# A change to a kernel

A Trainium2 kernel in Tile. Each change is traced through the code before it is run; then its result is given, and at the end why.

## The inputs

From the reference program:

~~~python
kernel_name = 'mk_conv_attn_hybrid_d2_conv_nhwc256_362c03'
~~~

The reference program's inputs, by name, type and shape:

~~~text
x: float32 [1, 64, 64, 256]
L0_conv_W1: float32 [256, 256, 1, 1]
L0_conv_W3: float32 [256, 256, 3, 3]
L0_conv_W5: float32 [256, 256, 5, 5]
L0_conv_Wdw: float32 [768, 1, 3, 3]
L0_conv_Wproj: float32 [256, 256, 1, 1]
L0_conv_temperature: float32 [8, 1, 1]
L1_attn_in_proj_w: float32 [2, 1024, 256]
L1_attn_conv_w: float32 [2, 512, 4]
L1_attn_conv_b: float32 [2, 512]
L1_attn_x_proj_w: float32 [2, 48, 512]
L1_attn_dt_proj_w: float32 [2, 512, 16]
L1_attn_dt_proj_b: float32 [2, 512]
L1_attn_A_log: float32 [2, 512, 16]
L1_attn_Dp: float32 [2, 512]
L1_attn_out_proj_w: float32 [2, 256, 512]
L1_attn_ln_g: float32 [256]
L1_attn_ln_b: float32 [256]
L1_attn_w1: float32 [512, 256]
L1_attn_b1: float32 [512]
L1_attn_w2: float32 [256, 512]
L1_attn_b2: float32 [256]
L1_ffn_Wr: float32 [256, 8]
L1_ffn_br: float32 [8]
L1_ffn_W1: float32 [8, 256, 512]
L1_ffn_b1: float32 [8, 512]
L1_ffn_W2: float32 [8, 512, 256]
L1_ffn_b2: float32 [8, 256]
L1_ffn_gamma: float32 [256]
L1_ffn_beta: float32 [256]
~~~

## The kernel

This version passes the check below. Parts that the changes do not touch are left out, as marked.

~~~python
from contextlib import ExitStack
import concourse.bass as bass
import concourse.tile as tile
from concourse import mybir
from concourse._compat import with_exitstack
from concourse.masks import make_identity
FP = mybir.dt.float32
BF = mybir.dt.bfloat16
I32 = mybir.dt.int32
U32 = mybir.dt.uint32
AF = mybir.ActivationFunctionType
ALU = mybir.AluOpType
AX = mybir.AxisListType
PSUM = bass.MemoryType.PSUM
DRAM = bass.MemoryType.DRAM
P = 128
H = W = 64
NT = H * W
C = 256
CT = C // P
N = 512
NCH = NT // N
NB = NT // P
ROWS = N // W
# ... lines 25 to 28 left out
ET = DI // P
DS = 16
DR = 16
# ... lines 32 to 46 left out
def step(gen, n=1):
    for _ in range(n):
        if gen is None or next(gen, StopIteration) is StopIteration:
            return False
    return True
def drain(gen):
    while step(gen):
        pass
class Ctx:
    def __init__(self, tc, pool, rows, small, gmat):
# ... lines 57 to 63 left out
        self.ident = pool.tile([P, P], FP, name="ident")
# ... lines 65 to 76 left out
def layer_norm(cx, pool, new_psum, src, dst, mul=None, rest=0):
    nc = cx.nc
    ps = new_psum()
    for t in range(CT):
        nc.tensor.matmul(ps, cx.mean_mat, src[:, t, :], start=t == 0, stop=t == CT - 1)
    yield
    xc = pool.tile([P, CT, N], FP, name="ln_xc", tag="ln_xc", bufs=1)
    nc.vector.tensor_tensor(xc, src, ps[:, None, :].to_broadcast([P, CT, N]), ALU.subtract)
    yield
    nc.scalar.activation(dst, xc, AF.Square)
    yield
    ps = new_psum()
    for t in range(CT):
        nc.tensor.matmul(ps, cx.mean_mat, dst[:, t, :], start=t == 0, stop=t == CT - 1)
    yield
    rstd = pool.tile([P, N], FP, name="ln_rstd", tag="ln_rstd", bufs=1)
    nc.scalar.activation(rstd[0:1, :], ps[0:1, :], AF.Identity, bias=cx.eps[0:1, :])
    row = cx.rows.tile([1, N], FP, name="ln_row", tag="ln_row", bufs=2)
    nc.sync.dma_start(out=row, in_=rstd[0:1, :])
    few = pool.tile([P, N // P], FP, name="ln_few", tag="ln_few", bufs=1)
    nc.sync.dma_start(out=few, in_=row.rearrange("o (p j) -> (o p) j", p=P))
    for _ in range(1 + rest):
        yield
    nc.gpsimd.tensor_tensor(few, few, cx.minus_half, ALU.pow)
    inv = cx.rows.tile([1, N], FP, name="ln_inv", tag="ln_inv", bufs=2)
    nc.sync.dma_start(out=inv.rearrange("o (p j) -> (o p) j", p=P), in_=few)
    nc.sync.dma_start(out=rstd, in_=inv.to_broadcast([P, N]))
    for _ in range(1 + rest):
# ... lines 105 to 140 stand in the diff
        heads = one.tile([P, 32], FP, name="heads")
        pick = one.tile([P, P], FP, name="pick")
        nc.vector.tensor_reduce(
            pick.rearrange("p (a b) -> p a b", b=32)[:, :, 0:1], cx.ident.rearrange("p (a b) -> p a b", b=32),
            AX.X, ALU.add,
        )
        nc.vector.tensor_copy(
# ... lines 148 to 159 stand in the diff
        KS = {"k": 3, "v": 5}
# ... lines 161 to 185 stand in the diff
            if kind == "v":
                plus(y, w[1], w[3])
                plus(x, x, w[4])
# ... lines 189 to 194 stand in the diff
                if kind == "k":
                    madd(x, w_[2], 4.0, w_[0])
# ... lines 197 to 283 stand in the diff
                while at["load"] < min(at["job"] + 3, len(jobs)):
                    (kind, half, t), i = jobs[at["load"]]
                    if kind != "q":
                        if (kind, t) not in ready:
                            break
                        u = us[at["load"]] = up.tile([P, 5, C], FP, name="u", tag="u")
                        outer = {0: 0, PTS[kind][-1]: KS[kind] - 1}
                        nc.sync.dma_start(
                            out=u[:, 0 : KS[kind], :],
                            in_=RAW[kind][t, outer[i]] if i in outer else UD[kind][t][i - 1],
                        )
                    at["load"] += 1
                n = at["job"]
                (kind, half, t), i = jobs[n]
                if n - at["used"] >= depth or n >= at["load"] or (kind != "q" and (kind, half, i) not in V):
# ... lines 299 to 309 stand in the diff
                    for dy in range(k):
                        for ci in range(CT):
                            nc.tensor.matmul(
                                rows4(ps), u[:, dy, P * ci : P * ci + P], v[:, dy : dy + HR, ci, :],
                                start=dy + ci == 0, stop=dy == k - 1 and ci == CT - 1,
                            )
# ... lines 316 to 329 stand in the diff
                nc.scalar.copy(c, two)
                plus(a, rows4(one_), rows4(c))
                plus(b, rows4(one_), rows4(c), ALU.subtract)
            f = ((-0.25, -0.5, -1.0, -2.0),) if kind == "k" else (
# ... lines 334 to 415 stand in the diff
            nc.vector.tensor_tensor(dm, dm, dm, ALU.mult)
            nc.vector.tensor_tensor(dm, dm, mv[:, :, 1], ALU.add)
# ... lines 418 to 515 stand in the diff
        qp = ctx.enter_context(tc.tile_pool(name="b_q", bufs=2))
        ep = ctx.enter_context(tc.tile_pool(name="b_e", bufs=10))
        sp = ctx.enter_context(tc.tile_pool(name="b_s", bufs=6))
        sm = ctx.enter_context(tc.tile_pool(name="b_sm", bufs=2))
        op = ctx.enter_context(tc.tile_pool(name="b_o", bufs=2))
        tl = ctx.enter_context(tc.tile_pool(name="b_tl", bufs=1))
        psc = ctx.enter_context(tc.tile_pool(name="b_psc", bufs=3, space=PSUM))
        pav = ctx.enter_context(tc.tile_pool(name="b_pav", bufs=1, space=PSUM))
        wpj = one.tile([P, CT, C], FP, name="wpj")
# ... lines 525 to 533 stand in the diff
        def load_q(c):
            q_t = qp.tile([P, CT, N], FP, name="q", tag="q")
            for t in range(CT):
                nc.sync.dma_start(out=q_t[:, t, :], in_=qd[t][:, N * c : N * c + N])
            return q_t
        def project(c, oT):
            xr = tl.tile([P, CT, N], FP, name="xr", tag="xr")
            nc.sync.dma_start(out=xr, in_=xT[:, N * c : N * c + N].rearrange("(t p) n -> p t n", p=P))
            yield
            ps = pair()
            for co in range(CT):
                for t in range(CT):
                    nc.tensor.matmul(
                        ps[:, co, :], wpj[:, t, P * co : P * co + P], oT[:, t, :],
# ... lines 548 to 551 left out
            nc.vector.tensor_tensor(x1, xr, ps, ALU.add)
            nc.sync.dma_start(out=x1d[c], in_=x1)
            yield
            u = tl.tile([P, CT, N], FP, name="u", tag="u")
            yield from layer_norm(cx, tl, lambda: pair()[:, 0, :], x1, u)
            nc.sync.dma_start(out=ud[c], in_=u)
            yield
        def add(xs, ys):
            out = []
            for x, y in zip(xs, ys):
                out.append(sp.tile([P, 2, N], FP, name="s", tag="s"))
                nc.vector.tensor_tensor(out[-1], x, y, ALU.add)
            return out
        def weigh(g, kb, es):
# ... lines 566 to 571 left out
            if kb == NB - 1:
                g.o = sm.tile([P, N], FP, name="o", tag="o")
                nc.scalar.copy(g.o, g.av)
        def sum_up(g, kb, ss):
# ... lines 576 to 579 left out
                    g.den[32 * h : 32 * h + 32, :], ones, ss[h // 2][:, h % 2, :],
                    start=kb == 3, stop=kb == NB - 1,
                )
            if kb == NB - 1:
                rs = sm.tile([P, N], FP, name="rs", tag="rs")
                nc.vector.reciprocal(rs, g.den)
                nc.vector.tensor_tensor(g.oT[:, g.t, :], g.o, rs, ALU.mult)
# ... lines 587 to 593 stand in the diff
                q_next = load_q(c + 1)
            oT = op.tile([P, CT, N], FP, name="oT", tag="oT")
            for t in range(CT):
                g, four = Group(t, oT), []
                for kb in range(NB):
                    ps = [pair(), pair()]
                    for h in range(4):
                        r = slice(32 * h, 32 * h + 32)
                        nc.tensor.matmul(
                            ps[h // 2][:, h % 2, :], kS[r, t, P * kb : P * kb + P], q_t[r, t, :],
# ... lines 604 to 606 left out
                    for i in range(2):
                        e = ep.tile([P, 2, N], FP, name="e", tag="e")
                        nc.scalar.activation(e, ps[i], AF.Exp)
                        es.append(e)
                    if last is not None:
                        weigh(*last)
                    if kb == 0:
                        g.av = pav.tile([P, N], FP, name="av", tag="av")
                    if due is not None and kb % 4 == 2:
                        sum_up(*due)
                        if kb == 2 and t == 0:
                            queue.append(project(c - 1, due[0].oT))
                    last = (g, kb, es)
                    four.append(es)
                    if len(four) == 2:
                        first = add(*four)
                    elif len(four) == 4:
                        second = add(*four[2:])
                        for x, y in zip(first, second):
                            nc.vector.tensor_tensor(x, x, y, ALU.add)
                        due, four = (g, kb, first), []
# ... lines 628 to 631 left out
        for task in queue + [project(NCH - 1, due[0].oT)]:
            drain(task)
def general_attention_phase(cx, xT, wproj, over, qs, qd, kd, vd, md, x1d, ud):
    nc, tc = cx.nc, cx.tc
    with tc.tile_pool(name="g_q", bufs=2) as pool:
# ... lines 637 to 641 left out
    with ExitStack() as ctx:
        one = ctx.enter_context(tc.tile_pool(name="g_one", bufs=1))
# ... lines 644 to 646 left out
        tl = ctx.enter_context(tc.tile_pool(name="g_tl", bufs=1))
        psc = ctx.enter_context(tc.tile_pool(name="g_psc", bufs=2, space=PSUM))
        pav = ctx.enter_context(tc.tile_pool(name="g_pav", bufs=2, space=PSUM))
        pmx = ctx.enter_context(tc.tile_pool(name="g_pmx", bufs=1, space=PSUM))
# ... lines 651 to 710 left out
        def project(c):
            xr = tl.tile([P, CT, N], FP, name="xr", tag="xr")
# ... lines 713 to 727 left out
            yield from layer_norm(cx, tl, lambda: pmx.tile([P, 2, N], FP, name="mx", tag="mx")[:, 0, :], x1, u)
# ... lines 729 to 740 left out
        drain(maxima(0))
        behind = None
        for p in range(4):
# ... lines 744 to 747 left out
            for c in range(NCH):
# ... lines 749 to 758 left out
                last = None
                for kb in range(NB):
# ... lines 761 to 769 left out
                    last = (kb, e)
# ... lines 771 to 779 left out
                if p == 3:
                    drain(behind)
                    behind = project(c)
            drain(behind)
def mamba_phase(cx, w_in, w_x, w_dt, w_out, w1, w2, x1d, ud, bcd, dtd, x2d, u2d, usum):
    nc, tc = cx.nc, cx.tc
    with ExitStack() as ctx:
        one = ctx.enter_context(tc.tile_pool(name="c_one", bufs=1))
        pr = ctx.enter_context(tc.tile_pool(name="c_pr", bufs=2))
        sp = ctx.enter_context(tc.tile_pool(name="c_sp", bufs=1))
# ... lines 790 to 793 left out
        tl = ctx.enter_context(tc.tile_pool(name="c_tl", bufs=1))
        pda = ctx.enter_context(tc.tile_pool(name="c_pda", bufs=2, space=PSUM))
        py = ctx.enter_context(tc.tile_pool(name="c_py", bufs=1, space=PSUM))
        pmm = ctx.enter_context(tc.tile_pool(name="c_pmm", bufs=2, space=PSUM))
        ptl = ctx.enter_context(tc.tile_pool(name="c_ptl", bufs=1, space=PSUM))
        win, wx, wout, aneg, halo, state, taps = [], [], [], [], [], [], []
        for d in range(2):
# ... lines 801 to 817 left out
            tp = one.tile([P, ET * 4, P], FP, name=f"taps{d}")
# ... lines 819 to 868 left out
        def prepare(i):
# ... lines 870 to 905 left out
            at = 0 if d else DR
# ... lines 907 to 947 left out
        def load_bc(i):
            tiles = []
# ... lines 950 to 957 left out
        def load_dt(i, e, j):
            tiles = []
# ... lines 960 to 1027 left out
        slots = [
            (i, e, k, j) for i in range(2 * NCH) for e in range(ET) for k in range(SQ) for j in (0, 2)
        ]
        SPS = ET * SQ * 2
        gots, bcs, dts, m_of, das, us, ys, hs = {}, {}, {}, {}, {}, {}, {}, {}
# ... lines 1033 to 1061 left out
        def sum_states(n):
            i, e, k, _ = slots[n]
# ... lines 1064 to 1081 left out
        with tc.manual_schedule(engines=ORDERED):
            load_u(0)
            drain(prepare(0))
# ... lines 1085 to 1091 left out
            for n, (i, e, k, j) in enumerate(slots):
                at = n % SPS
# ... lines 1094 to 1098 left out
                if nxt[0] < 2 * NCH:
                    if (k, j) == (SQ - 2, 0):
                        if e == ET - 1:
                            drain(prep)
# ... lines 1103 to 1122 left out
            drain(output(2 * NCH - 1))
            for t in tails:
                drain(t)
            drain(tail(NCH - 1))
def expert_phase(cx, experts, x2d, u2d, usum, outT):
    nc, tc = cx.nc, cx.tc
    with ExitStack() as ctx:
        one = ctx.enter_context(tc.tile_pool(name="d_one", bufs=1))
        io = ctx.enter_context(tc.tile_pool(name="d_io", bufs=3))
        hp = ctx.enter_context(tc.tile_pool(name="d_h", bufs=2))
        tl = ctx.enter_context(tc.tile_pool(name="d_tl", bufs=2))
        pmm = ctx.enter_context(tc.tile_pool(name="d_pmm", bufs=4, space=PSUM))
        po = ctx.enter_context(tc.tile_pool(name="d_po", bufs=2, space=PSUM))
        pln = ctx.enter_context(tc.tile_pool(name="d_pln", bufs=2, space=PSUM))
# ... lines 1137 to 1140 left out
        ps = pln.tile([P, N], FP, name="ln", tag="ln")
# ... lines 1142 to 1189 left out
        for k in range(2):
            row = one.tile([P, 1], U32, name=f"row{k}")
# ... lines 1192 to 1214 left out
        def finish(c, r, x):
            o = io.tile([P, CT, N], FP, name="o", tag="o")
            yield from layer_norm(cx, tl, lambda: pln.tile([P, N], FP, name="ln", tag="ln"), r, o)
# ... lines 1218 to 1225 left out
        for c in range(NCH):
# ... lines 1227 to 1249 left out
            drain(behind)
            behind = finish(c, r, x)
        drain(behind)
# ... lines 1253 to 1256 left out
):
    const = ctx.enter_context(tc.tile_pool(name="const", bufs=1))
    dram = ctx.enter_context(tc.tile_pool(name="dram", bufs=1, space=DRAM))
    nc = tc.nc
    cx = Ctx(tc, const, dram, small, gmat)
    usum = const.tile([P, CT, NCH], FP, name="usum")
    def scratch(n, shape, nm):
        return [dram.tile(shape, FP, name=f"{nm}{i}") for i in range(n)]
    qd = scratch(CT, [P, NT], "qd")
    kd = scratch(CT, [P, NT], "kd")
    qg = scratch(CT, [P, NT], "qg")
    md = scratch(4, [64, P], "md")
    x1d = scratch(NCH, [P, CT, N], "x1d")
    ud = scratch(NCH, [P, CT, N], "ud")
    bcd, dtd = scratch(2 * NCH, [2 * DS, N], "bcd"), scratch(4 * NCH, [ET, 32, 4, N], "dtd")
    x2d = scratch(NCH, [P, CT, N], "x2d")
    u2d = scratch(NCH, [P, CT, N], "u2d")
    vd = scratch(CT, [P, NB, P], "vd")
    uk = [scratch(4, [P, 3, C], f"uk{co}") for co in range(CT)]
    uv = [scratch(6, [P, 5, C], f"uv{co}") for co in range(CT)]
    x1g, ug, x2g, u2g, bcg, dtg = (
        scratch(NCH, [P, CT, N], "x1g"), scratch(NCH, [P, CT, N], "ug"), scratch(NCH, [P, CT, N], "x2g"),
        scratch(NCH, [P, CT, N], "u2g"), scratch(2 * NCH, [2 * DS, N], "bcg"),
        scratch(4 * NCH, [ET, 32, 4, N], "dtg"),
    )
    temp = const.tile([P, CT], FP, name="temp")
    nc.vector.tensor_scalar(temp, cx.col("temp", 0, CT), SAFE, -SAFE, ALU.min, ALU.max)
    over = const.tile([P, CT], FP, name="over")
    nc.vector.tensor_scalar(over, cx.col("temp", 0, CT), -1.0, None, ALU.mult)
    nc.vector.tensor_tensor(over, over, cx.col("temp", 0, CT), ALU.max)
    nc.vector.tensor_scalar(over, over, 1.0 / SAFE, 1.0, ALU.mult, ALU.max)
    hot = const.tile([P, NE], FP, name="hot")
    nc.vector.tensor_scalar(hot, cx.col("heads", 0, NE), -1.0, None, ALU.mult)
    nc.vector.tensor_tensor(hot, hot, cx.col("heads", 0, NE), ALU.max)
    hottest = const.tile([P, 1], FP, name="hottest")
# ... lines 1292 to 1301 stand in the diff
        general_attention_phase(cx, xT, wproj, over, qd, qg, kd, vd, md, x1g, ug)
        mamba_phase(cx, w_in, w_x, w_dt, w_out, w_m1, w_m2, x1g, ug, bcg, dtg, x2g, u2g, usum)
        expert_phase(cx, experts, x2g, u2g, usum, outT)
def _layout(i):
    import numpy as np
    def chan(a):
        a = a.reshape(-1, P, *a.shape[1:])
# ... lines 1309 to 1315 left out
    def conv_w(w):
        k = w.shape[-1]
        return w.reshape(CT, P, CT, P, k, k).transpose(0, 5, 3, 4, 2, 1).reshape(CT, k, P, k, C)
# ... lines 1319 to 1323 left out
    fields = {
        "wdw": chan(i["L0_conv_Wdw"].reshape(3 * C, 9)),
        "temp": chan(np.repeat(i["L0_conv_temperature"].reshape(-1), 32)),
        "lng": chan(i[a + "ln_g"]), "lnb": chan(i[a + "ln_b"]), "b1": chan(i[a + "b1"]), "b2": chan(i[a + "b2"]),
        "wr": chan(i[f + "Wr"]), "gamma": chan(i[f + "gamma"]), "beta": chan(i[f + "beta"]),
        "br": np.repeat(i[f + "br"][None, :], P, axis=0),
        "heads": np.repeat(i["L0_conv_temperature"].reshape(1, -1), P, axis=0),
# ... lines 1331 to 1375 left out
~~~

## The check

Each version is built for the chip and then run in the instruction-level simulator with its race detector on. The run must end, and the outputs must be finite and agree with the reference within bounds. A version can fail by a data race, a semaphore race, a deadlock, NaN or inf, wrong values, a read of memory that it has not written, or a refusal by the build. The simulator fills memory that was never written with NaN and refuses most reads of bytes that still belong to an earlier tile. Tile gives a tile its slot at its first write; tiles of one tag take their slots in the order in which the code first writes them, while other ready work may be reordered; a deadlock over slots is found when the kernel is built.

## Change 1, to the kernel above

~~~diff
--- before.py
+++ after.py
@@ -105,36 +105,36 @@
         yield
     (mul or nc.vector).tensor_tensor(dst, xc, rstd[:, None, :].to_broadcast([P, CT, N]), ALU.mult)
     yield
-def conv_phase(cx, xT, w1, w3, w5, temp, qd, kd, vd, uk, uv, kS):
+def conv_phase(cx, xT, w1, w3, w5, temp, qd, kd, vd, uk, uv):
     nc, tc = cx.nc, cx.tc
     HR = 32
     LAG = 24
     TX = W // 4
     with ExitStack() as ctx:
         one = ctx.enter_context(tc.tile_pool(name="a_one", bufs=1))
-        vp = ctx.enter_context(tc.tile_pool(name="a_v", bufs=1))
         up = ctx.enter_context(tc.tile_pool(name="a_u", bufs=3))
+        rp = ctx.enter_context(tc.tile_pool(name="a_r", bufs=1))
         tp = ctx.enter_context(tc.tile_pool(name="a_t", bufs=6))
         accp = ctx.enter_context(tc.tile_pool(name="a_acc", bufs=2))
         pcv = ctx.enter_context(tc.tile_pool(name="a_pcv", bufs=5, space=PSUM))
         pms = ctx.enter_context(tc.tile_pool(name="a_pms", bufs=3, space=PSUM))
-        xs = [kS[:, t, :].rearrange("p (h w) -> p h w", w=W) for t in range(CT)]
+        place = [one.tile([P, 36 * CT * TX], FP, name=f"v{i}") for i in range(9)]
         for t in range(CT):
-            for half in range(2):
+            for b in range(4):
                 nc.sync.dma_start(
-                    out=kS[:, t, 2048 * half : 2048 * half + 2048],
-                    in_=xT[P * t : P * t + P, 2048 * half : 2048 * half + 2048],
-                )
-        xpad = one.tile([P, H + 4, CT, W + 4], FP, name="xpad")
+                    out=place[4 * t + b][:, 0 : 16 * W], in_=xT[P * t : P * t + P, 16 * W * b : 16 * W * (b + 1)]
+                )
+        xpad = one.tile([P, H + 4, CT, 4, TX + 1], FP, name="xpad")
         nc.gpsimd.memset(xpad[:, 0:2], 0.0)
         nc.gpsimd.memset(xpad[:, H + 2 : H + 4], 0.0)
-        nc.gpsimd.memset(xpad[:, 2 : H + 2, :, 0:2], 0.0)
-        nc.gpsimd.memset(xpad[:, 2 : H + 2, :, W + 2 : W + 4], 0.0)
-        pad = one.tile([P, HR + 10, W + 2], FP, name="pad")
-        nc.gpsimd.memset(pad[:, :, 0], 0.0)
-        nc.gpsimd.memset(pad[:, :, W + 1], 0.0)
-        nc.gpsimd.memset(pad[:, HR + 9, :], 0.0)
-        edges = {k: one.tile([P, 9, W], FP, name=f"edge{i}") for i, k in enumerate((0, 1, "q"))}
+        nc.gpsimd.memset(xpad[:, 2 : H + 2, :, 0:2, 0], 0.0)
+        nc.gpsimd.memset(xpad[:, 2 : H + 2, :, 2:4, TX], 0.0)
+        pads = [one.tile([P, HR + 10, 6, TX], FP, name=f"pad{i}") for i in range(2)]
+        for pad in pads:
+            nc.gpsimd.memset(pad[:, :, 0, 0], 0.0)
+            nc.gpsimd.memset(pad[:, :, 5, TX - 1], 0.0)
+        edges = {k: one.tile([P, 9, 6, TX], FP, name=f"edge{i}") for i, k in enumerate((0, 1, "q"))}
+        out_t = one.tile([P, 4 * N], FP, name="out_t")
         wq = one.tile([P, CT, C], FP, name="wq")
         for t in range(CT):
             nc.sync.dma_start(out=wq[:, t, :], in_=w1[t, 0, :, 0, :])
@@ -148,12 +148,29 @@
             heads.rearrange("p (a b) -> p a b", b=8),
             pick.rearrange("p (a b) -> p a b", b=32)[:, :, 0:1].to_broadcast([P, 4, 8]),
         )
+        first_of = one.tile([P, 32], FP, name="first_of")
+        nc.vector.memset(first_of, 0.0)
+        for h in range(4):
+            nc.vector.memset(first_of[:, 8 * h : 8 * h + 1], 1.0)
         rep = one.tile([P, 4], FP, name="rep")
         for h in range(4):
             nc.vector.tensor_reduce(
                 rep[:, h : h + 1], cx.ident.rearrange("p (j a) -> p a j", a=32)[:, 8 * h, :], AX.X, ALU.add
             )
         nc.vector.tensor_copy(pick.rearrange("p (a b) -> p a b", b=32), rep[:, :, None].to_broadcast([P, 4, 32]))
+        pick_q = []
+        for t in range(CT):
+            x = tp.tile([P, 4, 32], FP, name="px", tag="t")
+            nc.vector.tensor_scalar(
+                x, heads[:, None, :].to_broadcast([P, 4, 32]), temp[:, t : t + 1], None, ALU.mult
+            )
+            y = one.tile([P, 4, 32], FP, name=f"px{t}")
+            nc.vector.tensor_tensor(y, x, first_of[:, None, :].to_broadcast([P, 4, 32]), ALU.mult)
+            ps = pms.tile([P, N], FP, name="ps", tag="ps")
+            nc.tensor.transpose(ps[:, 0:P], y.rearrange("p a b -> p (a b)"), cx.ident)
+            pq = one.tile([P, P], FP, name=f"pick_q{t}")
+            nc.vector.tensor_copy(pq, ps[:, 0:P])
+            pick_q.append(pq)
         wdw = one.tile([P, 54], FP, name="wdw_s")
         for kind, f in ((0, 1.0), (1, -1.0 / 6.0), (2, -2.0 / 9.0)):
             nc.vector.tensor_scalar(wdw[:, 18 * kind : 18 * kind + 18], cx.col("wdw", 18 * kind, 18), f, None, ALU.mult)
@@ -161,25 +178,23 @@
         PTS = {"k": (1, 2, 3, 4, 0, 5), "v": (1, 2, 3, 4, 5, 6, 0, 7)}
         RAW = {"k": w3, "v": w5}
         UD = {"k": uk, "v": uv}
-        def scratch():
-            return vp.tile([P, CT * 36 * TX * 2], FP, name="w", tag="w")
         def madd(out, x, f, y):
             nc.vector.scalar_tensor_tensor(out, x, f, y, ALU.mult, ALU.add)
         def plus(out, x, y, op=ALU.add):
             nc.vector.tensor_tensor(out, x, y, op)
-        def load_raw(kind, co, dy, tag):
+        def load_raw(kind, co, dy, pool=rp, tag="wr"):
             n = KS[kind]
-            r = vp.tile([P, 5, C], FP, name="wr", tag=tag)
-            nc.sync.dma_start(out=r[:, 0:n, :], in_=RAW[kind][co, :, :, dy, :].rearrange("x p c -> p x c"))
+            r = pool.tile([P, 5, C], FP, name="wr", tag=tag)
+            nc.gpsimd.dma_start(out=r[:, 0:n, :], in_=RAW[kind][co, :, :, dy, :].rearrange("x p c -> p x c"))
             return r
         def weights(kind, co, dy, r):
-            s = scratch()
-            x, y = s[:, 0:C], s[:, C : 2 * C]
+            s = tp.tile([P, 2, C], FP, name="wx", tag="t")
+            x, y = s[:, 0, :], s[:, 1, :]
             w = [r[:, i, :] for i in range(KS[kind])]
             def pair(i):
                 o = tp.tile([P, 2, C], FP, name="wo", tag="t")
                 return o, lambda: [
-                    nc.sync.dma_start(out=UD[kind][co][i + v - 1][:, dy, :], in_=o[:, v, :]) for v in range(2)
+                    nc.gpsimd.dma_start(out=UD[kind][co][i + v - 1][:, dy, :], in_=o[:, v, :]) for v in range(2)
                 ]
             o, store = pair(1)
             plus(x, w[0], w[2])
@@ -189,6 +204,7 @@
             plus(o[:, 0, :], x, y if kind == "v" else w[1])
             plus(o[:, 1, :], x, y if kind == "v" else w[1], ALU.subtract)
             store()
+            yield
             for i in (3, 5) if kind == "v" else (3,):
                 o, store = pair(i)
                 w_ = w if i == 3 else w[::-1]
@@ -197,87 +213,101 @@
                     odd = w_[1]
                 else:
                     madd(x, w_[4], 4.0, w_[2])
-                    madd(y, w_[3] if i == 3 else w_[3], 4.0, w_[1])
+                    madd(y, w_[3], 4.0, w_[1])
                     madd(x, x, 4.0, w_[0])
                     odd = y
                 madd(o[:, 0, :], odd, 2.0, x)
                 madd(o[:, 1, :], odd, -2.0, x)
                 store()
-        V = {}
-        def tiles(kind, half, *pts):
-            n = HR + KS[kind] - 1
-            out = []
-            for i in pts:
-                v = V[kind, half, i] = vp.tile([P, 36, CT, TX], FP, name=f"v{i}", tag=f"v{i}")
-                out.append(v[:, 0:n].rearrange("p r t j -> p (r t) j"))
-            return out
+                yield
+        V, free = {}, list(range(9))
         def inputs(kind, half):
             n = HR + KS[kind] - 1
             o = 3 - KS[kind] // 2 - 1
-            xr = xpad[:, HR * half + o : HR * half + o + n].rearrange("p r t w -> p (r t) w")
-            d = [xr[:, :, o + i : o + i + 4 * TX - 3 : 4] for i in range(8 if kind == "v" else 6)]
-            def temps():
-                s = scratch().rearrange("p (e n) -> p e n", e=2)[:, :, 0 : CT * n * TX]
-                return [s[:, e, :].rearrange("p (r j) -> p r j", j=TX) for e in range(2)]
-            e, f = temps()
-            a, b = tiles(kind, half, 1, 2)
+            xr = xpad[:, HR * half + o : HR * half + o + n].rearrange("p r t s e -> p (r t) s e")
+            d = []
+            for i in range(8 if kind == "v" else 6):
+                c = i if kind == "v" else i + 1
+                d.append(xr[:, :, c % 4, c // 4 : c // 4 + TX])
+            def at_place(i):
+                return place[i][:, 0 : n * CT * TX].rearrange("p (r j) -> p r j", j=TX)
+            def stand(i, s):
+                V[kind, half, i] = place[s].rearrange("p (r t j) -> p r t j", t=CT, j=TX)
+                where[kind, half, i] = s
+            for a in range(1, 7 if kind == "v" else 5, 2):
+                while len(free) < 3:
+                    yield False
+                pe, pf, pa = free[:3]
+                del free[:3]
+                e, f, x = at_place(pe), at_place(pf), at_place(pa)
+                if a == 1 and kind == "v":
+                    plus(e, d[2], d[6])
+                    plus(f, d[1], d[5])
+                    yield True
+                    madd(e, d[4], -4.25, e)
+                    madd(f, d[3], -4.25, f)
+                elif a == 1:
+                    madd(e, d[2], -4.0, d[4])
+                    madd(f, d[1], -4.0, d[3])
+                elif a == 3 and kind == "v":
+                    madd(e, d[6], 4.0, d[2])
+                    madd(f, d[5], 4.0, d[1])
+                    yield True
+                    madd(e, d[4], -5.0, e)
+                    madd(f, d[3], -5.0, f)
+                elif a == 3:
+                    plus(e, d[4], d[2], ALU.subtract)
+                    plus(f, d[3], d[1], ALU.subtract)
+                else:
+                    madd(e, d[2], 4.0, d[6])
+                    madd(f, d[1], 4.0, d[5])
+                    yield True
+                    madd(e, d[4], -5.0, e)
+                    madd(f, d[3], -5.0, f)
+                yield True
+                if a == 1:
+                    plus(x, e, f)
+                    plus(f, e, f, ALU.subtract)
+                elif a == 3:
+                    madd(x, f, 2.0, e)
+                    madd(f, f, -2.0, e)
+                else:
+                    madd(x, e, 2.0, f)
+                    nc.vector.scalar_tensor_tensor(f, e, 2.0, f, ALU.mult, ALU.subtract)
+                free.append(pe)
+                stand(a, pa)
+                stand(a + 1, pf)
+                yield True
+            while len(free) < 2:
+                yield False
+            pe, pf = free[:2]
+            del free[:2]
+            e, f = at_place(pe), at_place(pf)
             if kind == "v":
-                plus(e, d[2], d[6])
-                plus(f, d[1], d[5])
-                madd(e, d[4], -4.25, e)
-                madd(f, d[3], -4.25, f)
-            else:
-                madd(e, d[2], -4.0, d[4])
-                madd(f, d[1], -4.0, d[3])
-            plus(a, e, f)
-            plus(b, e, f, ALU.subtract)
-            yield
-            e, f = temps()
-            a, b = tiles(kind, half, 3, 4)
-            if kind == "v":
-                madd(e, d[6], 4.0, d[2])
-                madd(f, d[5], 4.0, d[1])
-                madd(e, d[4], -5.0, e)
-                madd(f, d[3], -5.0, f)
-            else:
-                plus(e, d[4], d[2], ALU.subtract)
-                plus(f, d[3], d[1], ALU.subtract)
-            madd(a, f, 2.0, e)
-            madd(b, f, -2.0, e)
-            yield
-            if kind == "v":
-                e, f = temps()
-                a, b = tiles(kind, half, 5, 6)
-                madd(e, d[2], 4.0, d[6])
-                madd(f, d[1], 4.0, d[5])
-                madd(e, d[4], -5.0, e)
-                madd(f, d[3], -5.0, f)
-                madd(a, e, 2.0, f)
-                nc.vector.scalar_tensor_tensor(b, e, 2.0, f, ALU.mult, ALU.subtract)
-                yield
-                e, f = temps()
-                a, b = tiles(kind, half, 0, 7)
                 plus(e, d[2], d[4], ALU.subtract)
                 plus(f, d[3], d[5], ALU.subtract)
+                yield True
                 madd(e, e, 5.25, d[6])
                 madd(f, f, 5.25, d[7])
-                plus(a, e, d[0], ALU.subtract)
-                plus(b, f, d[1], ALU.subtract)
+                yield True
+                plus(e, e, d[0], ALU.subtract)
+                plus(f, f, d[1], ALU.subtract)
             else:
-                e, f = temps()
-                a, b = tiles(kind, half, 0, 5)
                 madd(e, d[0], 4.0, d[4])
                 madd(f, d[1], 4.0, d[5])
-                madd(a, d[2], -5.0, e)
-                madd(b, d[3], -5.0, f)
-            yield
+                yield True
+                madd(e, d[2], -5.0, e)
+                madd(f, d[3], -5.0, f)
+            stand(0, pe)
+            stand(PTS[kind][-1], pf)
+            yield True
         units = [("k", h, t) for h in range(2) for t in range(CT)]
         for i in range(4):
             units += [("q", i % 2, i // 2), ("v", i // 2, i % 2)]
         jobs = [
             (u, i) for u in units for i in (range(4) if u[0] == "q" else PTS[u[0]])
         ]
-        ready, us, ms = set(), {}, {}
+        ready, us, ms, where = set(), {}, {}, {}
         at = {"load": 0, "job": 0, "used": 0}
         def feed(depth=4):
             while at["job"] < len(jobs):
@@ -299,11 +329,11 @@
                     return
                 ps = ms[n] = pcv.tile([P, N], FP, name="cv", tag="cv")
                 if kind == "q":
-                    r = 2 + HR * half + ROWS * i
+                    r, s = 2 + HR * half + 16 * (i // 2), 2 - 2 * (i % 2)
                     for ci in range(CT):
                         nc.tensor.matmul(
-                            ps.rearrange("p (h w) -> p h w", w=W), wq[:, t, P * ci : P * ci + P],
-                            xpad[:, r : r + ROWS, ci, 2 : W + 2], start=ci == 0, stop=ci == CT - 1,
+                            ps.rearrange("p (h s j) -> p h s j", s=2, j=TX), wq[:, t, P * ci : P * ci + P],
+                            xpad[:, r : r + 16, ci, s : s + 2, i % 2 : i % 2 + TX], start=ci == 0, stop=ci == CT - 1,
                         )
                 else:
                     k, u, v = KS[kind], us.pop(n), V[kind, half, i]
@@ -316,14 +346,20 @@
                 at["job"] += 1
         def product():
             feed()
+            while at["used"] not in ms:
+                assert step_fill()
+                feed()
+            n = at["used"]
             at["used"] += 1
-            return ms.pop(at["used"] - 1)
+            (kind, half, t), i = jobs[n]
+            if kind != "q" and t == CT - 1:
+                free.append(where.pop((kind, half, i)))
+            return ms.pop(n)
         def rows4(x):
             return x.rearrange("p (r j) -> p r j", j=TX)
-        def transform_out(kind, r0, hook):
-            s = scratch()
-            p, q, r, m = [rows4(s[:, N * i : N * i + N]) for i in range(4)]
-            y = [pad[:, r0 : r0 + HR, 1 + i : 2 + i + 4 * TX - 4 : 4] for i in range(4)]
+        def transform_out(kind, pad, r0):
+            p, q, r, m = [rows4(out_t[:, N * i : N * i + N]) for i in range(4)]
+            y = [pad[:, r0 : r0 + HR, 1 + i, :] for i in range(4)]
             def pair(a, b):
                 one_, two = product(), product()
                 c = tp.tile([P, N], FP, name="c", tag="t")
@@ -334,82 +370,117 @@
                 (-1 / 80, -1 / 40, -1 / 20, -1 / 10), (-1 / 10, -1 / 20, -1 / 40, -1 / 80)
             )
             pair(p, q)
+            yield
             for n, fs in enumerate(f):
                 pair(r, m)
                 madd(y[1], m, fs[1], y[1] if n else q)
                 madd(y[2], r, fs[2], y[2] if n else p)
                 madd(q, m, fs[3], q)
                 madd(p, r, fs[0], p)
-                if n == 0:
-                    hook()
+                yield
             lo, hi = (-1.5, -6.0) if kind == "k" else (4.5, -4.5)
             madd(y[0], rows4(product()), lo, p)
             madd(y[3], rows4(product()), hi, q)
-        def depthwise(kind, half, t, dst):
+            sides(pad, r0)
+            yield
+        def sides(pad, r0):
+            nc.scalar.copy(pad[:, r0 : r0 + HR, 0, 1:TX], pad[:, r0 : r0 + HR, 4, 0 : TX - 1])
+            nc.scalar.copy(pad[:, r0 : r0 + HR, 5, 0 : TX - 1], pad[:, r0 : r0 + HR, 1, 1:TX])
+        def depthwise(kind, half, t, pad):
             row0, n = (LAG, H - LAG) if half else (0, LAG)
             ch = {"q": 0, "k": CT, "v": 2 * CT}[kind] + t
-            off = LAG if half else 0
-            cuts = [(row0, n // 2), (row0 + n // 2, n // 2)]
-            def piece(row, m, tap):
+            dst = accp.tile([P, (H - LAG) * W], FP, name="acc", tag="acc")
+            def piece(b, tap):
                 dy, dx = divmod(tap, 3)
+                m = n // 2
                 return (
-                    dst[:, (row - row0) * W : (row - row0 + m) * W].rearrange("p (h w) -> p h w", w=W),
-                    pad[:, row + dy - off : row + dy - off + m, dx : dx + W], wdw[:, 9 * ch + tap : 9 * ch + tap + 1],
-                )
-            o, src, w_ap = piece(*cuts[1], 0)
-            nc.scalar.activation(o, src, AF.Copy, scale=w_ap)
-            o, src, w_ap = piece(*cuts[0], 0)
-            nc.vector.tensor_scalar(o, src, w_ap, None, ALU.mult)
-            for row, m in cuts:
+                    dst[:, m * W * b : m * W * (b + 1)].rearrange("p (h w) -> p h w", w=W),
+                    pad[:, m * b + dy : m * b + dy + m, dx : dx + 4, :].rearrange("p h s j -> p h (s j)"),
+                    wdw[:, 9 * ch + tap : 9 * ch + tap + 1],
+                )
+            for b in range(2):
+                o, src, w_ap = piece(b, 0)
+                nc.scalar.activation(o, src, AF.Copy, scale=w_ap)
+            for b in range(2):
                 for tap in range(1, 9):
-                    o, src, w_ap = piece(row, m, tap)
+                    o, src, w_ap = piece(b, tap)
                     nc.vector.scalar_tensor_tensor(o, src, w_ap, o, ALU.mult, ALU.add)
+                    yield
+                if kind == "v":
+                    turn(dst, t, row0 * W // P, n * W // P // 2 * b, n * W // P // 2)
+            if kind != "v":
+                c0 = row0 // ROWS
+                rows_left.extend((dst[:, N * j : N * j + N], kind, t, c0 + j) for j in range(n // ROWS))
+                while rows_left:
+                    norm_sums(rows_left[:4])
+                    del rows_left[:4]
         def norm_sums(chunks):
             ps = pms.tile([P, N], FP, name="ps", tag="ps")
             for j, (a, _, _, _) in enumerate(chunks):
                 sq = tp.tile([P, N], FP, name="sq", tag="t")
                 nc.scalar.activation(sq, a, AF.Square)
                 nc.tensor.matmul(ps[32 * j : 32 * j + 32, :], heads, sq, start=True, stop=True)
-            return ps
+            later(lambda: norm_inverse(chunks, ps))
         def norm_inverse(chunks, ps):
             n = 32 * len(chunks)
-            rn = tp.tile([P, N], FP, name="rn", tag="t")
+            rn = rp.tile([P, N], FP, name="rn", tag="rn", bufs=2)
             nc.vector.tensor_scalar(rn[0:n, :], ps[0:n, :], 1e-24, None, ALU.max)
             nc.scalar.activation(rn[0:n, :], rn[0:n, :], AF.Sqrt)
             nc.vector.reciprocal(rn[0:n, :], rn[0:n, :])
-            return rn
-        def norm_apply(chunks, rn):
-            for j, (a, kind, t, c) in enumerate(chunks):
+            norm_back(chunks, rn, 0)
+        def norm_back(chunks, rn, j0):
+            got = []
+            for j in range(j0, min(j0 + 2, len(chunks))):
+                kind, t = chunks[j][1:3]
                 ps = pms.tile([P, N], FP, name="ps", tag="ps")
                 r = slice(32 * j, 32 * j + 32)
-                nc.tensor.matmul(ps, pick[r, :], rn[r, :], start=True, stop=True)
+                nc.tensor.matmul(ps, (pick_q[t] if kind == "q" else pick)[r, :], rn[r, :], start=True, stop=True)
+                got.append((chunks[j], ps))
+            later(lambda: norm_apply(chunks, rn, j0 + 2, got))
+        def norm_apply(chunks, rn, j0, got):
+            for (a, kind, t, c), ps in got:
+                plus(a, a, ps, ALU.mult)
                 if kind == "q":
-                    nc.vector.scalar_tensor_tensor(a, a, temp[:, t : t + 1], ps, ALU.mult, ALU.mult)
-                else:
-                    plus(a, a, ps, ALU.mult)
-                nc.sync.dma_start(out=(qd if kind == "q" else kd)[t][:, N * c : N * c + N], in_=a)
-        def turn(acc, t, half):
-            b0, n = (LAG * W // P, (H - LAG) * W // P) if half else (0, LAG * W // P)
-            for g in range(0, n, 4):
+                    s = tp.tile([P, N], FP, name="qo", tag="t")
+                    nc.scalar.copy(
+                        s.rearrange("p (h j r) -> p h r j", j=TX, r=4), a.rearrange("p (h r j) -> p h r j", r=4, j=TX)
+                    )
+                    a = s
+                nc.gpsimd.dma_start(out=(qd if kind == "q" else kd)[t][:, N * c : N * c + N], in_=a)
+            if j0 < len(chunks):
+                norm_back(chunks, rn, j0)
+        def turn(acc, t, at0, b0, n):
+            for g in range(b0, b0 + n, 4):
+                m = min(4, b0 + n - g)
                 ps = pms.tile([P, 4, P], FP, name="ps", tag="ps")
-                for i in range(4):
+                for i in range(m):
                     nc.tensor.transpose(ps[:, i, :], acc[:, P * (g + i) : P * (g + i + 1)], cx.ident)
                 s = tp.tile([P, 4, P], FP, name="vs", tag="t")
-                nc.scalar.copy(s, ps)
-                nc.sync.dma_start(out=vd[t][:, b0 + g : b0 + g + 4, :], in_=s)
+                nc.scalar.copy(s[:, 0:m, :], ps[:, 0:m, :])
+                nc.gpsimd.dma_start(out=vd[t][:, at0 + g : at0 + g + m, :], in_=s[:, 0:m, :])
+        rows_left, events, clock = [], [], [0]
+        def later(f, lag=2):
+            events.append((clock[0] + lag, f))
+        def tick():
+            clock[0] += 1
+            due = [f for n, f in events if n <= clock[0]]
+            events[:] = [(n, f) for n, f in events if n > clock[0]]
+            for f in due:
+                f()
         with tc.manual_schedule(engines=ORDERED):
-            raw = [load_raw("k", 0, dy, f"v{5 + dy}") for dy in range(3)]
+            raw = [load_raw("k", 0, dy, accp, "acc") for dy in range(2)] + [load_raw("k", 0, 2)]
             mv = one.tile([P, CT, 2], FP, name="mv")
             stats = one.tile([P, CT, NCH, 6], FP, name="stats")
             for t in range(CT):
                 for c in range(NCH):
-                    nc.vector.bn_stats(stats[:, t, c, :], kS[:, t, N * c : N * c + N])
+                    nc.vector.bn_stats(stats[:, t, c, :], place[4 * t + c // 2][:, N * (c % 2) : N * (c % 2) + N])
                 nc.vector.bn_aggr(mv[:, t, :], stats[:, t].rearrange("p c s -> p (c s)"))
             gmean = one.tile([P, CT], FP, name="gmean")
             grstd = one.tile([P, CT], FP, name="grstd")
+            gbias = one.tile([P, CT], FP, name="gbias")
             ps = pms.tile([P, N], FP, name="ps", tag="ps")
             nc.tensor.matmul(ps[:, 0:CT], cx.gmat, mv[:, :, 0], start=True, stop=True)
-            weights("k", 0, 0, raw[0])
+            drain(weights("k", 0, 0, raw[0]))
             nc.vector.tensor_copy(gmean, ps[:, 0:CT])
             dm = one.tile([P, CT], FP, name="dm")
             nc.vector.tensor_tensor(dm, mv[:, :, 0], gmean, ALU.subtract)
@@ -418,98 +489,95 @@
             ps = pms.tile([P, N], FP, name="ps", tag="ps")
             nc.tensor.matmul(ps[:, 0:CT], cx.gmat, dm, start=True, stop=True)
             nc.scalar.activation(grstd, ps[:, 0:CT], AF.Sqrt, bias=cx.eps)
-            weights("k", 0, 1, raw[1])
-            weights("k", 0, 2, raw[2])
+            drain(weights("k", 0, 1, raw[1]))
+            nc.vector.reciprocal(grstd, grstd)
+            nc.vector.scalar_tensor_tensor(gbias, gmean, -1.0, grstd, ALU.mult, ALU.mult)
+            def normalise(b):
+                for t in range(CT):
+                    x = place[4 * t + b][:, 0 : 16 * W].rearrange("p (h j r) -> p h r j", j=TX, r=4)
+                    for s in range(2):
+                        out = xpad[:, 2 + 16 * b : 18 + 16 * b, t, 2 - 2 * s : 4 - 2 * s, s : s + TX]
+                        x_s = x[:, :, 2 * s : 2 * s + 2, :]
+                        if t == 0:
+                            nc.vector.tensor_scalar(
+                                out, x_s, gmean[:, t : t + 1], grstd[:, t : t + 1], ALU.subtract, ALU.mult
+                            )
+                        else:
+                            nc.scalar.activation(
+                                out, x_s, AF.Identity, scale=grstd[:, t : t + 1], bias=gbias[:, t : t + 1]
+                            )
+            for b in range(3):
+                normalise(b)
+            drain(weights("k", 0, 2, raw[2]))
             ready.add(("k", 0))
-            nc.vector.reciprocal(grstd, grstd)
-            def normalise(r, n):
-                for t in range(CT):
-                    nc.vector.tensor_scalar(
-                        xpad[:, 2 + r : 2 + r + n, t, 2 : W + 2], xs[t][:, r : r + n, :],
-                        gmean[:, t : t + 1], grstd[:, t : t + 1], ALU.subtract, ALU.mult,
-                    )
-            pieces = [("k", 1, dy) for dy in range(3)] + [("v", co, dy) for co in range(CT) for dy in range(5)]
-            waiting = []
-            def more(n=1):
-                for _ in range(n):
-                    if not waiting and pieces:
-                        waiting.append((*pieces[0], load_raw(*pieces.pop(0), "wr")))
-                    if waiting:
-                        kind, co, dy, r = waiting.pop()
-                        weights(kind, co, dy, r)
-                        if dy == KS[kind] - 1:
-                            ready.add((kind, co))
-                        if pieces:
-                            waiting.append((*pieces[0], load_raw(*pieces.pop(0), "wr")))
-            normalise(0, HR + 2)
             first = inputs("k", 0)
-            step(first)
-            feed()
-            more()
-            step(first)
-            normalise(HR + 2, H - HR - 2)
-            more()
-            step(first)
-            more()
-            sums, ready_norms, rows_left = [], [], []
-            def close_norms():
-                while sums:
-                    chunks, ps = sums.pop(0)
-                    ready_norms.append((chunks, norm_inverse(chunks, ps)))
-            fill = {
-                ("k", 0, 0): [1, 1], ("k", 0, 1): [1, ("k", 1), 1], ("k", 1, 0): [1, 1], ("k", 1, 1): [1, ("v", 0), 1],
-                ("q", 0, 0): [1], ("v", 0, 0): [1], ("q", 1, 0): [1], ("v", 0, 1): [("v", 1)],
-            }
-            for kind, half, t in units:
-                r0 = 9 if half else 1
+            for _ in range(2):
+                step(first)
+            normalise(3)
+            def all_weights(pieces):
+                r = load_raw(*pieces[0])
+                for n, p in enumerate(pieces):
+                    yield from (True for _ in weights(*p, r))
+                    if n + 1 < len(pieces):
+                        r = load_raw(*pieces[n + 1])
+                    if p[2] == KS[p[0]] - 1:
+                        ready.add(p[0:2])
+            fills = [
+                first, all_weights([("k", 1, dy) for dy in range(3)]), inputs("k", 1),
+                all_weights([("v", 0, dy) for dy in range(5)]), inputs("v", 0),
+                all_weights([("v", 1, dy) for dy in range(5)]), inputs("v", 1),
+            ]
+            def step_fill():
+                while fills:
+                    r = next(fills[0], None)
+                    if r is not None:
+                        return r
+                    fills.pop(0)
+                return False
+            share = {"k": 6, "q": 4, "v": 3}
+            before = None
+            for n, (kind, half, t) in enumerate(units):
+                pad, r0 = pads[n % 2], 9 if half else 1
                 edge = edges["q" if kind == "q" else t]
                 if half:
-                    nc.scalar.copy(pad[:, 0:9, 1 : W + 1], edge)
+                    nc.scalar.copy(pad[:, 0:9], edge)
+                    nc.gpsimd.memset(pad[:, HR + 9, :, :], 0.0)
                 else:
-                    nc.gpsimd.memset(pad[:, 0, :], 0.0)
+                    nc.gpsimd.memset(pad[:, 0, :, :], 0.0)
                 if kind == "q":
-                    for c in range(4):
-                        ps = product()
-                        nc.scalar.copy(
-                            pad[:, r0 + ROWS * c : r0 + ROWS * c + ROWS, 1 : W + 1], ps.rearrange("p (h w) -> p h w", w=W)
-                        )
-                    close_norms()
+                    def evacuate():
+                        for i in range(4):
+                            r = r0 + 16 * (i // 2)
+                            nc.scalar.copy(
+                                pad[:, r : r + 16, 1 + 2 * (i % 2) : 3 + 2 * (i % 2), :],
+                                product().rearrange("p (h s j) -> p h s j", s=2, j=TX),
+                            )
+                        sides(pad, r0)
+                        yield
+                    main, groups = evacuate(), 1
                 else:
-                    transform_out(kind, r0, close_norms)
-                feed()
+                    main, groups = transform_out(kind, pad, r0), len(PTS[kind]) // 2
+                for g in range(groups):
+                    step(main)
+                    feed()
+                    tick()
+                    for _ in range(-(-18 // groups)):
+                        step(before)
+                    for _ in range(share[kind]):
+                        step_fill()
+                    feed()
+                drain(main)
+                drain(before)
                 if not half:
-                    nc.scalar.copy(edge, pad[:, LAG : LAG + 9, 1 : W + 1])
-                for f in fill.get((kind, half, t), []):
-                    if f == 1:
-                        more()
-                    else:
-                        for _ in inputs(*f):
-                            feed()
-                        feed()
-                row0, n = (LAG, H - LAG) if half else (0, LAG)
-                if kind == "k":
-                    dst = kS[:, t, row0 * W : (row0 + n) * W]
-                else:
-                    dst = accp.tile([P, (H - LAG) * W], FP, name="acc", tag="acc")
-                depthwise(kind, half, t, dst)
-                while ready_norms:
-                    norm_apply(*ready_norms.pop(0))
-                if kind == "v":
-                    turn(dst, t, half)
-                else:
-                    c0 = row0 // ROWS
-                    rows_left += [(dst[:, N * j : N * j + N], kind, t, c0 + j) for j in range(n // ROWS)]
-                    last = (kind, half, t) == ("k", 1, 1)
-                    while len(rows_left) > 3 or rows_left and (kind == "q" or last):
-                        sums.append((rows_left[:4], norm_sums(rows_left[:4])))
-                        rows_left = rows_left[4:]
-            close_norms()
-            while ready_norms:
-                norm_apply(*ready_norms.pop(0))
+                    nc.scalar.copy(edge, pad[:, LAG : LAG + 9])
+                before = depthwise(kind, half, t, pad)
+            drain(before)
+            while events:
+                tick()
 class Group:
     def __init__(self, t, oT):
         self.t, self.oT = t, oT
-def attention_phase(cx, xT, wproj, qd, kS, vd, x1d, ud):
+def attention_phase(cx, xT, wproj, qd, kd, vd, x1d, ud):
     nc, tc = cx.nc, cx.tc
     with ExitStack() as ctx:
         one = ctx.enter_context(tc.tile_pool(name="b_one", bufs=1))
@@ -525,9 +593,11 @@
         nc.sync.dma_start(out=wpj, in_=wproj)
         ones = one.tile([P, 32], FP, name="ones")
         nc.vector.memset(ones, 1.0)
+        kS = one.tile([P, CT, NT], FP, name="kS")
         vT = one.tile([P, NB, C], FP, name="vT")
-        def load_v(t):
+        def load_kv(t):
             for b in range(0, NB, 8):
+                nc.sync.dma_start(out=kS[:, t, P * b : P * b + 8 * P], in_=kd[t][:, P * b : P * b + 8 * P])
                 nc.sync.dma_start(out=vT[:, b : b + 8, P * t : P * t + P], in_=vd[t][:, b : b + 8, :])
         def pair():
             return psc.tile([P, 2, N], FP, name="sc", tag="sc")
@@ -587,7 +657,7 @@
         behind, last, due, queue = None, None, None, []
         q_next = load_q(0)
         for t in range(CT):
-            load_v(t)
+            load_kv(t)
         for c in range(NCH):
             q_t = q_next
             if c + 1 < NCH:
@@ -1292,10 +1362,8 @@
     nc.vector.tensor_reduce(hottest, hot, AX.X, ALU.max)
     beyond = const.tile([P, 1], I32, name="beyond")
     nc.vector.tensor_scalar(beyond, hottest, SAFE, None, ALU.is_gt)
-    with tc.tile_pool(name="kv", bufs=1) as kv:
-        kS = kv.tile([P, CT, NT], FP, name="kS")
-        conv_phase(cx, xT, w1, w3, w5, temp, qd, kd, vd, uk, uv, kS)
-        attention_phase(cx, xT, wproj, qd, kS, vd, x1d, ud)
+    conv_phase(cx, xT, w1, w3, w5, temp, qd, kd, vd, uk, uv)
+    attention_phase(cx, xT, wproj, qd, kd, vd, x1d, ud)
     mamba_phase(cx, w_in, w_x, w_dt, w_out, w_m1, w_m2, x1d, ud, bcd, dtd, x2d, u2d, usum)
     expert_phase(cx, experts, x2d, u2d, usum, outT)
     with tc.If(nc.values_load(beyond[0:1, 0:1]) > 0):
~~~

### Trace

1. The hunks in order.
- 105: `kS` leaves `conv_phase`. Nine SBUF tiles `place` [P,1152] hold x and later V. `xpad` becomes [P,68,2,4,17]. Two `pads` [P,42,6,16], wider `edges`, `out_t`, pool `a_r`.
- 148: `first_of`, `pick_q` (PE transpose into tag `ps`), temperature folded into the pick matrix.
- 161, 189: `weights` becomes a generator on tag `t`. Raw loads and stores move to the GpSimd queue.
- 197: `inputs` takes places from a Python list `free`.
- 299: the q matmul gets 4-D operands.
- 316: `product` frees places and pulls fills.
- 334: `sides`, generator `depthwise`, deferred norms (`later`), tags `acc` (2), `rn` (2), `ps` (3), `t` (6).
- 418: `normalise` by 16-row blocks, new main loop.
- 525, 587, 1292: attention loads `kS` from `kd`.

2. Does the new `xpad` layout hold? Padded column c sits at (s=c%4, e=c//4). Image column w=4j+r has c=w+2. For r=0,1 that is s=2,3, e=j, and `normalise` with s=0 writes `2:4, 0:TX`. For r=2,3 it is s=0,1, e=j+1, written as `0:2, 1:17`. Columns 0,1 are `[0:2, 0]` and 66,67 are `[2:4, TX]`, both memset. All 68 are written. `d[i]` reads c=i+4j for v and c=i+1+4j for k, as the old strided slices did; the largest is c=7, `[3, 1:17]`, in range.

3. Are the x rows overwritten before they are read? `free` starts as 0..8, and place[4t+b] holds block b. The two `step(first)` calls come before `normalise(3)`. The first takes 0,1,2 and writes e, f to places 0,1. The second writes place 2 and frees 0. Blocks b=0..2 were normalised earlier in program order, and `normalise(3)` reads places 3 and 7, untouched. `inputs("k",0)` reads `xpad` rows 1..34, image rows up to 32, inside block 2. Places 3,4,5 are taken on the next step, after `normalise(3)`.

4. Place recycling. A place is freed in `product` when job n with t=1 is consumed; its matmuls were traced by then (`n in ms`). k half 0 holds six places (2,1,5,4,6,7), leaving 8,0,3. `inputs("k",1)` takes those three, then yields False until unit (k,0,1) frees 2,1. Could `assert step_fill()` trip? In unit 0 `first` needs 5 calls: product 3 pulls two, and group 0's six fills finish it. Weights k,1 (6 yields) end in groups 0–1, `ready` set in group 2. Unit 1 frees two places per group, and the remaining pairs of k,1 follow: a=3 after group 0, the last pair after group 1. Weights v,0 (15 yields) run over units 1–2. `inputs("v",0)` has three spare places during unit 2–3 and gains two per group in unit 3. For v half 1, one place is spare; unit (v,0,1) frees two per group, and when (v,1,0) asks for a point all eight old places are free. No forced pull meets a False yield. Condition lines 299–309 are partly context, and `feed` checks `(kind, half, i) not in V`.

5. `pads`. Slot 1+r holds w=4j+r, slot 0 holds w=4j−1, slot 5 holds w=4j+4. `sides` copies slot 4 [0:15] to slot 0 [1:16] and slot 1 [1:16] to slot 5 [0:15]; the two corners are memset for all 42 rows and never dirtied, since edge copies carry zeros. `piece` with `dx:dx+4` gives output order (r,j). Half 0 reads rows 0..25 of written 0..32. Half 1: m=20, rows up to 20+2+20=42, with 0..8 from `edge`, 9..40 new, 41 memset. Image row R maps to pad row R−23, so output row 24 reads rows 23..25 at pad 0..2. `edge` holds old pad rows 24..32, image 23..31, side slots included. Unit n+2 reuses a pad only after `drain(before)` for unit n in unit n+1. A stale row 0 from a half-1 unit is re-zeroed at each half-0 unit.

6. Edge keys. k: (0,0),(0,1) write edges 0,1, read by (1,0),(1,1). Then q(0,0), v(0,0), q(1,0), v(0,1), q(0,1), v(1,0), q(1,1), v(1,1): each half-1 unit follows its writer.

7. q matmul. For i%2=0 it reads s=2:4, e=0:16, residues 0,1, evacuated to slots 1:3. For i%2=1 it reads s=0:2, e=1:17, residues 2,3, to slots 3:5. Output 16·2·16=512 fp32 fills one bank; the moving operand has three free dims, starting at dim 0 partitions.

8. Token order. k and v both leave in (h,r,j) order, so keys and values match, and attention sums over keys. q is restored by the copy `(h j r)` ← `(h r j)`. `turn`: half 0 has 6 blocks per b (4+2), half 1 has 10 (4+4+2) from at0=12; b=0 covers 12·64=768=6·128 and 20·64=1280=10·128 columns, finished before its `turn`. Blocks 0..31 are all stored. `kd` gets chunks 0..2 and 3..7, and `load_kv` reads them under the same name.

9. `pick_q`. `heads[p,c]` is 1 where p//32=c//8. y[p,a,c]=temp[p] for c=8·(p//32). The transpose gives pq[32a+c,p], so with lhsT rows 32j.. the output at p is temp[p]·rn[32j+8h]. That equals the old `temp`·`pick` product. The fp32 transpose writes PSUM and VectorE reads it.

10. Tag `ps`, 3 slots. Ticks per unit: k 3, q 1, v 4; call unit 0's ticks 1–3. Depthwise needs 17 steps. Unit 0's ends in unit 1 after tick 6 (S0, due 8). Tick 8: inverse frees S0, backs B,B. After 9: S1. Tick 10: apply frees two, one new back. Tick 11: inverse S1, two backs: three live. Tick 12: apply frees one. After 12: unit 2's five chunks give Sa, then Sb, while two backs are live until tick 13. Is that four? Sb's matmul waits for a slot released by VectorE multiplies traced at tick 13, after unit 4's evacuation. Before tick 13 come ScalarE copies of `product()` outputs. Those q jobs: unit 3's last product sets used to 24, so the `feed` after tick 12 traces jobs 24..27 before Sb. TensorE has them ahead of Sb, ScalarE evacuates, and the `feed` before tick 13 only adds matmuls behind. The tick-13 apply needs only earlier matmuls, then frees two slots, so Sb proceeds. Its third back queues behind Sb and gets the second slot. After 13: unit 3 adds Sc, Sd with Sa, Sb, B live. Sc needs Sa released at tick 14.

11. Following that. Unit 5 is v(0,0). Group 0 runs VectorE on products before tick 14. Its jobs 28..31 were traced by the `feed` before tick 13 if V and weights stood; fills in unit 3 (18 calls) supplied points 1,2 at least. So they precede Sc. Tick 14: inverses of Sa, Sb free two slots, taken by Sc, Sd; then backs for group a want two, b one. The third slot holds the tick-13 back, applied at tick 15. Before tick 15, group 1's VectorE work needs jobs 30,31, traced early if points 3,4 stood. At tick 15, in event order, that apply frees one slot, for back a1. Inverse Sc frees one (a2), inverse Sd one (b). Backs for c then wait on the applies at tick 16. Group 2's VectorE work, before tick 16, needs jobs 32,33, fed after group 0's step, before tick 14's backs, when points 5,6 stand. Tick 16 applies a1,a2,b. Group 3 needs jobs 34,35, fed before tick 15 when points 0,7 stand, else behind the c backs, which clear at tick 16. No cycle on tag `ps` alone up to tick 16, provided those points stood.

12. Tag `rn`, 2 slots. Tick 14 makes rn_a, rn_b. Tick 15: rn_c needs a release. rn_a has backs 3,4 untraced until tick 16; rn_b is released by back b, third in TensorE's queue. In tick 15 VectorE frees one `ps` slot (a1), then the max into rn_c waits for back b. Back a2 needs a slot: held are Sc, Sd, a1. Sc is freed only by that same max, Sd by a later one, a1 at tick 16. Step 11's releases therefore do not occur: VectorE waits on TensorE, TensorE on VectorE. The definition of `ORDERED` is left out; the cycle assumes it fixes TensorE and VectorE order.

13. Weighing. Layout and values close. The slot cycle rn_c → back b → back a2 → `ps` slot → rn_c follows from traced order on every schedule, and same-tag first writes keep code order. It should be found at build as a deadlock over slots.

Verdict before the run: it deadlocks (chance of passing: 10 in 100).

### Result

The version deadlocked.

~~~text
DeadlockException: Deadlock detected!
Tile acc_1031 (needed by I-1032, InstActivation from kernel.py::403) is waiting for a slot of tag 'acc' (without tag= or offset=, a tile's tag is its name) of pool 'a_acc' (bufs=2); all of that tag's slots are held by acc_671, acc_873.
Tile u_1165 (needed by I-1166, InstDMACopy from kernel.py::321) is waiting for a slot of tag 'u' (without tag= or offset=, a tile's tag is its name) of pool 'a_u' (bufs=3); all of that tag's slots are held by u_1060, u_1086, u_1094.
Tile cv_1057 (needed by I-1058, InstMatmult from kernel.py::334) is waiting for a slot of tag 'cv' (without tag= or offset=, a tile's tag is its name) of pool 'a_pcv' (bufs=5); all of that tag's slots are held by cv_1007, cv_1018, cv_1046, cv_972, cv_984.
If the tiles on a line above must be live at the same time, raise bufs= for their tag or give some of them another tag.
  line 1440, in kernel: with tile.TileContext(nc) as tc:
~~~

## Trying a fix

By count, `acc_671` and `acc_873` are the accumulators of units 0 and 1, and `acc_1031` that of unit 2. Unit 0 reaches `norm_sums` after tick 6. With `lag=2` its inverse falls at tick 8 and its applies at ticks 10 and 12. Unit 2's first depthwise step is traced after tick 10, so its `nc.scalar.activation` needs a slot that only tick 12's VectorE multiply releases, and that multiply stands behind unit 2's own taps. The `u` and `cv` lines are likely followers. Deferring through `later` set this off. A repair must finish older norms before another unit's norms open. Flushing `events` ahead of `norm_sums` does so and also clears the `rn` and `ps` cycle of step 12; a larger `bufs` for `acc` would leave that cycle.

~~~diff
--- before.py
+++ after.py
@@ -410,4 +410,6 @@
                     turn(dst, t, row0 * W // P, n * W // P // 2 * b, n * W // P // 2)
             if kind != "v":
+                while events:
+                    tick()
                 c0 = row0 // ROWS
                 rows_left.extend((dst[:, N * j : N * j + N], kind, t, c0 + j) for j in range(n // ROWS))
~~~

Unit n's depthwise now ends with all older norms traced, so each `acc` allocation finds at most one accumulator with later uses. At most two `rn` tiles are open. Tag `ps` peaks at three: two sums plus one `turn` tile, or two backs plus one. In traced order every tag printed then has a free slot. The flush adds no space. What remains is a wrong value or a race that the deadlock hid. Chance of passing: 77 in 100.

The patched version passed the check.

The pass confirms that tracing older norms first removes the `acc` deadlock; the patched version was not run on a chip. It cures the fault, giving up the spread of pending norm stages over ticks. "A repair must finish older norms" is too strong: more slots with shorter lags could also serve. "Unit n's depthwise now ends with all older norms traced" fails for v units, which skip the flush. The `rn`/`ps` claim was not tested alone. "only tick 12's VectorE multiply releases" stops one step short: the slot is released by the GpSimd store of that chunk, which waits for the multiply.

## Why change 1 failed

The rule comes from the message: tiles of one tag that are live together need that many `bufs`, or another tag. It bites here because unit 0's last multiply, which the releasing store waits for, is traced behind unit 2's own taps under `manual_schedule`. That VectorE keeps the traced order is assumed, since the definition of `ORDERED` is left out. In the original kernel, k's `dst` was `kS`, so the k units took no `acc` slot for it.

On a chip. The build stops while the instructions are being ordered, so no program exists and nothing reaches a chip.

The trace in hindsight. The deadlock was forecast through a wrong cause: tag `acc` was listed in step 1 and never counted.
- Step 13, "The slot cycle rn_c → back b → back a2 → `ps` slot → rn_c": a deadlock was found at build, as forecast, but the message names `acc`, `u` and `cv`, not `rn` or `ps`. The `acc` cycle closes after tick 10, before the tick-15 `rn`/`ps` cycle, which no run showed; in the patched version the flush ahead of `norm_sums` keeps those norms from overlapping.
- Step 4, "needs 5 calls: product 3 pulls two": four yields remain, and group 0's six fills precede product 3, which pulls none. The same step's "`ready` set in group 2" is false too: four of group 0's fills finish `first` and two start the k,1 weights, so group 1's fifth fill resumes past the sixth yield and sets `ready` there.
- Step 10, "the `feed` after tick 12 traces jobs 24..27 before Sb": the `feed` after tick 12 comes behind Sb; the jobs are all traced by the `feed` before tick 12.
- Step 11, "fills in unit 3 (18 calls) supplied points 1,2 at least": by the count of yields, the second fill of unit 2's group 1 already makes v half 0's points 1 and 2 stand; unit 3's fills supply the other six.

Step 12 rested on the left-out `ORDERED`, so step 13's "on every schedule" is too strong; the result is consistent with fixed engine order.

To carry over. When a change defers a tile's last reader through a `later`/`tick` queue under a fixed engine order, list for every pool tag the tick of each first write and each last use. Take the earliest tick at which live tiles exceed `bufs` while the releasing instruction, or one that it waits for, stands behind the waiter or behind an instruction that depends on it.
